# A change to a kernel

A Trainium2 kernel in raw Bass. Each change is traced through the code before it is run; then its result is given, and at the end why.

## The kernel

This version passes the check below.

~~~python
import concourse.bass as bass
from concourse import mybir
from contextlib import ExitStack
def gated_cross_attention_ffn(
    nc: bass.Bass,
    x: bass.AP,
    ctx_2048: bass.AP,
    mask_BxS2_bk0: bass.AP,
    g_xattn: bass.AP,
    g_ffn: bass.AP,
    w_gating: bass.AP,
    w_linear: bass.AP,
    out: bass.AP,
):
    f32, f32r = mybir.dt.float32, mybir.dt.float32r
    bf16, f8 = mybir.dt.bfloat16, mybir.dt.float8e4
    u8, u16 = mybir.dt.uint8, mybir.dt.uint16
    ALU = mybir.AluOpType
    ACT = mybir.ActivationFunctionType
    B, S, D = x.shape
    K = ctx_2048.shape[1]
    HID = w_gating.shape[2]
    P = 128
    KD = D // P
    QT = S // P
    J = B * QT
    NF = K // P
    NT = NF + 1
    TAIL = K - NF * P
    TPAD = TAIL + TAIL % 2
    KPAD = NF * P + TPAD
    GT = 4
    NG = (NT + GT - 1) // GT
    BANK = 512
    CF = (NG - 1) * KD + 1
    HT = HID // P
    HALF = BANK
    NH = B * S // HALF
    WC = 6
    RING = 3
    EPS = 1e-5
    SCALE = float(D) ** -0.5
    NEG = 1e30
    x_v = x.rearrange("b (q p) d -> p (b q) d", p=P)
    out_v = out.rearrange("b (q p) d -> (b q) p d", p=P)
    def c_fills(b):
        return [("C", b, i) for i in range(CF)]
    order = c_fills(0)[:4] + [("X", 0)] + c_fills(0)[4:] + [("R", 0)]
    for b in range(B):
        j = QT * b
        if b == 0:
            order += [("S", j, g) for g in range(NG)] + [("M", j)] + [("X", i) for i in range(1, B)] + [("E", j)]
        else:
            p = j - 1
            order += [("S", j, 0), ("S", j, 1), ("T", p, 0), ("S", j, 2), ("T", p, 1), ("S", j, 3), ("M", j),
                      ("T", p, 2), ("V", p, 0), ("T", p, 3), ("E", j), ("V", p, 1), ("V", p, 2), ("V", p, 3), ("A", p)]
        n = j + 1
        order += [("S", n, 0), ("S", n, 1), ("T", j, 0), ("S", n, 2), ("T", j, 1), ("S", n, 3), ("M", n), ("V", j, 0)]
        if b + 1 < B:
            c = c_fills(b + 1)
            order += [c[0], ("T", j, 2), c[1], ("E", n), ("V", j, 1), ("T", j, 3), c[2]]
            order += [("L", b - 1)] if b >= 1 else []
            order += [("V", j, 2), c[3], c[4]]
            order += [("N", b - 1)] if b >= 1 else []
            order += [("V", j, 3), c[5], c[6], ("R", b + 1), ("A", j)]
        else:
            order += [("T", j, 2), ("E", n), ("V", j, 1), ("T", j, 3), ("L", b - 1), ("V", j, 2), ("N", b - 1),
                      ("V", j, 3), ("A", j)]
        order += [("W", i) for i in range(QT * b, min(QT * b + QT, WC))]
    h = [("H", i) for i in range(NH * HT)]
    y = [("Y", i) for i in range(J)]
    p = J - 1
    order += [("T", p, 0), h[0], ("T", p, 1), h[1], ("V", p, 0), ("T", p, 2), ("V", p, 1), ("T", p, 3), ("V", p, 2),
              ("V", p, 3), ("A", p), h[2], h[3], h[4], h[5], ("L", B - 1), h[6], h[7], ("N", B - 1),
              h[8], h[9], y[0], h[10], h[11], y[1], h[12], h[13], h[14], h[15]] + y[2:]
    fills = [s for s in order if s[0] in "XCTN"]
    at = {f: i for i, f in enumerate(fills)}
    at_hi = {f: i for i, f in enumerate(f for f in fills if f[0] != "N")}
    with ExitStack() as stack:
        def sb(name, shape, dt):
            return stack.enter_context(nc.sbuf_tensor(name, shape, dt))
        def ps(name, shape, dt):
            return stack.enter_context(nc.psum_tensor(name, shape, dt))
        def sem(name):
            return stack.enter_context(nc.semaphore(name))
        cn = [sb(f"cn{i}", [P, NT, D], f32) for i in range(2)]
        chl = [sb(f"chl{i}", [P, NT, 2 * D], f32r) for i in range(2)]
        cT_hi = sb("cT_hi", [P, KD, KPAD], f32r)
        cT_lo = sb("cT_lo", [P, KD, KPAD], f32r)
        sp = sb("sp", [P, 2, KPAD], f32)
        pT_hi = sb("pT_hi", [P, NT, P], f32r)
        pT_lo = sb("pT_lo", [P, NT, P], f32r)
        mrow = sb("mrow", [P, 2, K], u8)
        bias = sb("bias", [P, 2, K], bf16)
        xs = sb("xs", [P, J, D], f32)
        xT_hi = sb("xT_hi", [P, J, KD, P], f32r)
        xT_lo = sb("xT_lo", [P, J, KD, P], f32r)
        xn2 = sb("xn2", [P, QT, D], f32)
        x2T = sb("x2T", [P, KD, B * S], f8)
        ws = sb("ws", [P, 2, HID], f32)
        wc = sb("wc", [P, 2, HID], bf16)
        wq = sb("wq", [P, WC, HID], bf16)
        act = sb("act", [P, NH, HT, HALF], f8)
        xn = act[:, :, :, :].rearrange("p a b c -> p (a b c)").bitcast(f32).rearrange("p (j d) -> p j d", j=J)
        gate = sb("gate", [P, 2, HALF], bf16)
        ident = sb("ident", [P, P], f32)
        half_pow = sb("half_pow", [P, J], f32)
        st = sb("st", [P, J, 6], f32)
        mv = sb("mv", [P, J, 2], f32)
        ve = sb("ve", [P, J], f32)
        rstd = sb("rstd", [P, J], f32)
        st2 = sb("st2", [P, J, 6], f32)
        mv2 = sb("mv2", [P, J, 2], f32)
        ve2 = sb("ve2", [P, J], f32)
        rstd2 = sb("rstd2", [P, J], f32)
        graw = sb("graw", [P, 2], f32)
        tg = sb("tg", [P, 2], f32)
        mx = sb("mx", [P, J], f32)
        nb = sb("nb", [P, J], f32)
        vt = sb("vt", [P, J], f32)
        rs = sb("rs", [P, J], f32)
        ri = sb("ri", [P, J], f32)
        fo = sb("fo", [P, J], f32)
        w1 = wq[:, 0:4, :].rearrange("p (g k) h -> p g k h", g=2)
        w2 = wq[:, 4:6, :].rearrange("p c (t d) -> p (c t) d", d=D)
        scores = ps("scores", [P, NG, BANK], f32)
        ring = [ps(f"ring{i}", [P, BANK], f32) for i in range(RING)]
        pv = ps("pv", [P, BANK], f32)
        spare = [(at[("N", B - 1)] + i) % RING for i in range(RING)]
        hbanks = [(scores[:, 0, :], scores[:, 1, :]), (scores[:, 2, :], scores[:, 3, :]), (ring[spare[1]][:, :], pv[:, :])]
        ybank = [ring[spare[0]], ring[spare[2]]]
        def pair(i):
            return (hbanks[i], None) if i < 2 else (hbanks[(i - 2) % 3], None if i == 4 else i - 2 if i < 4 else i - 3)
        x_in = [sem("x_in0"), sem("x_in1")]
        g_in = sem("g_in")
        c_in = [[sem(f"c_in{i}{g}") for g in range(NG)] for i in range(2)]
        m_in = [sem("m_in0"), sem("m_in1")]
        w_in = [sem("w_in0"), sem("w_in1")]
        pad_zero = sem("pad_zero")
        ident_ready = sem("ident_ready")
        pool_link = sem("pool_link")
        dve_link = sem("dve_link")
        tg_ready = sem("tg_ready")
        var_ready = sem("var_ready")
        rstd_ready = sem("rstd_ready")
        xn_ready = sem("xn_ready")
        bias_ready = sem("bias_ready")
        c_hi = sem("c_hi")
        c_lo = sem("c_lo")
        filled = sem("filled")
        hi_ready = sem("hi_ready")
        freed = sem("freed")
        scored = sem("scored")
        masked = sem("masked")
        nb_ready = sem("nb_ready")
        exp_ready = sem("exp_ready")
        pv_done = sem("pv_done")
        pv_used = sem("pv_used")
        var2_ready = sem("var2_ready")
        rstd2_ready = sem("rstd2_ready")
        xn2_ready = sem("xn2_ready")
        wc_ready = sem("wc_ready")
        w_ready = sem("w_ready")
        h_full = sem("h_full")
        gate_ready = sem("gate_ready")
        act_ready = sem("act_ready")
        y_full = sem("y_full")
        y_added = sem("y_added")
        out_done = sem("out_done")
        def group(g):
            return (GT * g, min(GT * g + GT, NF), P) if g < NG - 1 else (NF, NT, TAIL)
        def split_out(f, hi):
            if f[0] == "X":
                t = xT_hi if hi else xT_lo
                return t[:, QT * f[1]:QT * (f[1] + 1), :, :].rearrange("p q k n -> p (q k n)"), (P, BANK)
            if f[0] == "T":
                t = pT_hi if hi else pT_lo
                t0, t1, parts = group(f[2])
                return t[0:parts, t0:t1, :].rearrange("p t n -> p (t n)"), (parts, (t1 - t0) * P)
            t = cT_hi if hi else cT_lo
            g, k = divmod(f[2], KD)
            if g < NG - 1:
                return t[:, k, BANK * g:BANK * (g + 1)], (P, BANK)
            return t[:, :, NF * P:KPAD], (P, KD * TPAD)
        def bank_view(f, size):
            v = ring[at[f] % RING][0:size[0], 0:size[1]]
            return v.rearrange("p (k n) -> p k n", k=KD) if f[0] == "C" and f[2] == CF - 1 else v
        block = stack.enter_context(nc.Block())
        @block.sync
        def _(sp_eng):
            def load_ctx(b):
                if b >= 2:
                    sp_eng.wait_ge(filled, at[("C", b - 2, CF - 1)] + 1)
                    sp_eng.wait_ge(c_lo, NG * (b - 1))
                rows = ctx_2048[b, 0:NF * P, :].rearrange("(p t) d -> p t d", t=NF)
                for g in range(NG - 1):
                    t0, t1, _ = group(g)
                    sp_eng.dma_start(cn[b % 2][:, t0:t1, :], rows[:, t0:t1, :]).then_inc(c_in[b % 2][g], 16)
                if b == 0:
                    sp_eng.wait_ge(pad_zero, 2)
                sp_eng.dma_start(cn[b % 2][0:TAIL, NF, :], ctx_2048[b, NF * P:K, :]).then_inc(c_in[b % 2][NG - 1], 16)
            def load_mask(b):
                if b >= 2:
                    sp_eng.wait_ge(bias_ready, b - 1)
                sp_eng.dma_start(mrow[:, b % 2, :], mask_BxS2_bk0[b:b + 1, :].broadcast_to([P, K])).then_inc(m_in[b % 2], 16)
            def load_w(i):
                if i >= 2:
                    sp_eng.wait_ge(w_ready, i - 1)
                if i < 4:
                    src = w_gating[i // KD, P * (i % KD):P * (i % KD + 1), :]
                    dst = ws[:, i % 2, :]
                else:
                    src = w_linear[(i - 4) * HID // 2:(i - 3) * HID // 2, :].rearrange("(t p) d -> p t d", p=P)
                    dst = ws[:, i % 2, :].rearrange("p (t d) -> p t d", d=D)
                sp_eng.dma_start(dst, src).then_inc(w_in[i % 2], 16)
            load_ctx(0)
            load_mask(0)
            sp_eng.dma_start(xs[:, QT:J, :], x_v[:, QT:J, :]).then_inc(x_in[1], 16)
            load_ctx(1)
            load_mask(1)
            load_w(0)
            load_w(1)
            load_ctx(2)
            load_mask(2)
            load_w(2)
            load_w(3)
            load_ctx(3)
            load_mask(3)
            load_w(4)
            load_w(5)
            for j in range(J):
                sp_eng.wait_ge(y_added, j + 1)
                sp_eng.dma_start(out_v[j], xs[:, j, :]).then_inc(out_done, 16)
            sp_eng.wait_ge(out_done, 16 * J)
        @block.gpsimd
        def _(pool):
            links = [0]
            def link(ins):
                links[0] += 1
                ins.then_inc(pool_link, 1)
                pool.wait_ge(pool_link, links[0])
            def mask_bias(b):
                pool.wait_ge(m_in[b % 2], 16 * (b // 2 + 1))
                if b >= 2:
                    pool.wait_ge(masked, QT * (b - 1))
                nc.gpsimd.tensor_scalar(bias[:, b % 2, 0:NF * P].rearrange("p (t k) -> p t k", t=NF),
                                        mrow[:, b % 2, 0:NF * P].rearrange("p (k t) -> p t k", t=NF),
                                        NEG, -NEG, ALU.mult, ALU.add)
                nc.gpsimd.tensor_scalar(bias[:, b % 2, NF * P:K], mrow[:, b % 2, NF * P:K],
                                        NEG, -NEG, ALU.mult, ALU.add).then_inc(bias_ready, 1)
            def ctx_lo(b):
                for g in range(NG):
                    t0, t1, parts = group(g)
                    pool.wait_ge(c_hi, NG * b + g + 1)
                    if g == NG - 1:
                        pool.wait_ge(c_lo, NG * b + g)
                    nc.gpsimd.tensor_tensor(chl[b % 2][0:parts, t0:t1, D:2 * D], cn[b % 2][0:parts, t0:t1, :],
                                            chl[b % 2][0:parts, t0:t1, 0:D].bitcast(f32), ALU.subtract).then_inc(c_lo, 1)
                pool.wait_ge(c_lo, NG * (b + 1))
            def round_w(i):
                pool.wait_ge(wc_ready, i + 1)
                link(nc.gpsimd.tensor_tensor(ws[:, i % 2, :], ws[:, i % 2, :], wc[:, i % 2, :], ALU.add))
                nc.gpsimd.tensor_tensor(wq[:, i, :], ws[:, i % 2, :], wc[:, i % 2, :], ALU.subtract).then_inc(w_ready, 1)
            link(nc.gpsimd.memset(ident[:], 0.0))
            nc.gpsimd.affine_select(out=ident[:], in_=ident[:], compare_op=ALU.not_equal, fill=1.0, base=0,
                                    pattern=[[-1, P]], channel_multiplier=1).then_inc(ident_ready, 1)
            link(nc.gpsimd.memset(half_pow[:], -0.5))
            pool.wait_ge(var_ready, 1)
            nc.gpsimd.tensor_tensor(rstd[:, 0:QT], ve[:, 0:QT], half_pow[:, 0:QT], ALU.pow).then_inc(rstd_ready, 1)
            mask_bias(0)
            ctx_lo(0)
            pool.wait_ge(var_ready, 2)
            nc.gpsimd.tensor_tensor(rstd[:, QT:J], ve[:, QT:J], half_pow[:, QT:J], ALU.pow).then_inc(rstd_ready, 1)
            mask_bias(1)
            for b in range(B):
                if b >= 1:
                    pool.wait_ge(var2_ready, QT * b)
                    j = QT * (b - 1)
                    nc.gpsimd.tensor_tensor(rstd2[:, j:j + QT], ve2[:, j:j + QT], half_pow[:, 0:QT],
                                            ALU.pow).then_inc(rstd2_ready, 1)
                if b + 1 < B:
                    ctx_lo(b + 1)
                    if b + 2 < B:
                        mask_bias(b + 2)
                    round_w(QT * b)
                    round_w(QT * b + 1)
            pool.wait_ge(var2_ready, J)
            nc.gpsimd.tensor_tensor(rstd2[:, J - QT:J], ve2[:, J - QT:J], half_pow[:, 0:QT], ALU.pow).then_inc(rstd2_ready, 1)
        @block.scalar
        def _(actor):
            def fill_hi(f):
                actor.wait_ge(filled, at[f] + 1)
                dst, size = split_out(f, True)
                nc.scalar.activation(dst, bank_view(f, size), ACT.Copy).then_inc(hi_ready, 1)
            def ctx_hi(b):
                if b >= 2:
                    actor.wait_ge(pv_done, QT * (b - 1))
                for g in range(NG):
                    t0, t1, parts = group(g)
                    actor.wait_ge(c_in[b % 2][g], 16 * (b // 2 + 1))
                    nc.scalar.activation(chl[b % 2][0:parts, t0:t1, 0:D], cn[b % 2][0:parts, t0:t1, :],
                                         ACT.Copy).then_inc(c_hi, 1)
            def exp(j):
                actor.wait_ge(nb_ready, j + 1)
                nc.scalar.activation(sp[:, j % 2, 0:K], sp[:, j % 2, 0:K], ACT.Exp, bias=nb[:, j:j + 1],
                                     scale=SCALE, accum_out=rs[:, j:j + 1]).then_inc(exp_ready, 1)
            actor.dma_start(graw[:, 0:1], g_xattn.rearrange("(a b) -> a b", a=1).broadcast_to([P, 1])).then_inc(g_in, 16)
            actor.dma_start(graw[:, 1:2], g_ffn.rearrange("(a b) -> a b", a=1).broadcast_to([P, 1])).then_inc(g_in, 16)
            actor.dma_start(xs[:, 0:QT, :], x_v[:, 0:QT, :]).then_inc(x_in[0], 16)
            actor.wait_ge(g_in, 32)
            nc.scalar.activation(tg[:], graw[:], ACT.Tanh).then_inc(tg_ready, 1)
            def gelu(i):
                actor.wait_ge(h_full, i + 1)
                if i >= 2:
                    actor.wait_ge(act_ready, i - 1)
                nc.scalar.activation(gate[:, i % 2, :], pair(i)[0][0],
                                     ACT.Gelu_apprx_tanh).then_inc(gate_ready, 1)
            for s in order:
                if s[0] in "XCT":
                    fill_hi(s)
                elif s[0] == "E":
                    exp(s[1])
                elif s[0] == "R":
                    ctx_hi(s[1])
                elif s[0] == "H":
                    gelu(s[1])
        @block.vector
        def _(dve):
            links = [0]
            def link(ins):
                links[0] += 1
                ins.then_inc(dve_link, 1)
                dve.wait_ge(dve_link, links[0])
            def stats(tiles, src, st_, mv_, ve_, ready):
                for j in tiles:
                    last = nc.vector.bn_stats(st_[:, j, :], src[:, j, :])
                link(last)
                for j in tiles:
                    last = nc.vector.bn_aggr(mv_[:, j, :], st_[:, j, :])
                link(last)
                a, z = tiles[0], tiles[-1] + 1
                nc.vector.tensor_scalar(ve_[:, a:z], mv_[:, a:z, 1], EPS, None, ALU.add).then_inc(ready, 1)
            def normed(j):
                nc.vector.tensor_scalar(xn[:, j, :], xs[:, j, :], mv[:, j, 0:1], rstd[:, j:j + 1],
                                        ALU.subtract, ALU.mult).then_inc(xn_ready, 1)
            def fill_lo(f):
                dve.wait_ge(hi_ready, at_hi[f] + 1)
                dst, size = split_out(f, False)
                hi, _ = split_out(f, True)
                nc.vector.tensor_tensor(dst, bank_view(f, size), hi.bitcast(f32), ALU.subtract).then_inc(freed, 1)
            def mask_max(j):
                b = j // QT
                dve.wait_ge(scored, j + 1)
                dve.wait_ge(bias_ready, b + 1)
                if j >= 2:
                    dve.wait_ge(filled, at[("T", j - 2, NG - 1)] + 1)
                nc.vector.tensor_tensor_reduce(
                    out=sp[:, j % 2, 0:K], in0=scores[:, :, :].rearrange("p a b -> p (a b)")[:, 0:K],
                    in1=bias[:, b % 2, :], scale=1.0, scalar=-3e38, op0=ALU.add, op1=ALU.max,
                    accum_out=mx[:, j:j + 1]).then_inc(masked, 1)
                dve.wait_ge(masked, j + 1)
                nc.vector.tensor_scalar(nb[:, j:j + 1], mx[:, j:j + 1], -SCALE, None, ALU.mult).then_inc(nb_ready, 1)
            def add_attention(j):
                if j == 0:
                    dve.wait_ge(tg_ready, 1)
                nc.vector.tensor_scalar(vt[:, j:j + 1], mx[:, j:j + 1], -0.5 * NEG, tg[:, 0:1],
                                        ALU.is_gt, ALU.mult)
                dve.wait_ge(exp_ready, j + 1)
                link(nc.vector.reciprocal(ri[:, j:j + 1], rs[:, j:j + 1]))
                link(nc.vector.tensor_tensor(fo[:, j:j + 1], ri[:, j:j + 1], vt[:, j:j + 1], ALU.mult))
                dve.wait_ge(pv_done, j + 1)
                link(nc.vector.scalar_tensor_tensor(out=xs[:, j, :], in0=pv[:, D:2 * D], scalar=fo[:, j:j + 1],
                                                    in1=xs[:, j, :], op0=ALU.mult, op1=ALU.add))
                nc.vector.scalar_tensor_tensor(out=xs[:, j, :], in0=pv[:, 0:D], scalar=fo[:, j:j + 1],
                                               in1=xs[:, j, :], op0=ALU.mult, op1=ALU.add).then_inc(pv_used, 1)
                dve.wait_ge(pv_used, j + 1)
                stats([j], xs, st2, mv2, ve2, var2_ready)
            def normed2(b):
                dve.wait_ge(rstd2_ready, b + 1)
                if b >= 1:
                    dve.wait_ge(filled, at[("N", b - 1)] + 1)
                for q in range(QT):
                    j = QT * b + q
                    nc.vector.tensor_scalar(xn2[:, q, :], xs[:, j, :], mv2[:, j, 0:1], rstd2[:, j:j + 1],
                                            ALU.subtract, ALU.mult).then_inc(xn2_ready, 1)
            def to_e4m3(b):
                f = ("N", b)
                dve.wait_ge(filled, at[f] + 1)
                nc.vector.tensor_copy(x2T[:, :, S * b:S * (b + 1)],
                                      ring[at[f] % RING][:, :].rearrange("p (k n) -> p k n", k=KD),
                                      saturate=False).then_inc(freed, 1)
            def w_grid(i):
                dve.wait_ge(w_in[i % 2], 16 * (i // 2 + 1))
                if i >= 2:
                    dve.wait_ge(w_ready, i - 1)
                top = ws[:, i % 2, :].bitcast(u16).rearrange("p (n two) -> p n two", two=2)[:, :, 1]
                link(nc.vector.tensor_scalar(wc[:, i % 2, :].bitcast(u16), top, 0x7F80, None, ALU.bitwise_and))
                nc.vector.tensor_scalar(wc[:, i % 2, :], wc[:, i % 2, :], 2.0 ** -6, 1.5 * 2.0 ** 20,
                                        ALU.max, ALU.mult).then_inc(wc_ready, 1)
            def hidden(i):
                dve.wait_ge(gate_ready, i + 1)
                nc.vector.tensor_tensor(act[:, i // HT, i % HT, :], pair(i)[0][1], gate[:, i % 2, :],
                                        ALU.mult, saturate=False).then_inc(act_ready, 1)
            nc.vector.memset(cn[0][64:96, NF, :], 0.0).then_inc(pad_zero, 1)
            nc.vector.memset(cn[1][64:96, NF, :], 0.0).then_inc(pad_zero, 1)
            def add_ffn(j):
                dve.wait_ge(y_full, j + 1)
                nc.vector.scalar_tensor_tensor(out=xs[:, j, :], in0=ybank[j % 2][:, 0:D], scalar=tg[:, 1:2],
                                               in1=xs[:, j, :], op0=ALU.mult, op1=ALU.add).then_inc(y_added, 1)
            dve.wait_ge(x_in[0], 16)
            stats(list(range(QT)), xs, st, mv, ve, var_ready)
            for s in order:
                if s[0] in "XCT":
                    if s == ("C", 0, 2):
                        dve.wait_ge(rstd_ready, 1)
                        for j in range(QT):
                            normed(j)
                    if s == ("X", 1):
                        dve.wait_ge(rstd_ready, 2)
                        for j in range(QT, J):
                            normed(j)
                    fill_lo(s)
                elif s[0] == "N":
                    to_e4m3(s[1])
                elif s[0] == "M":
                    if s[1] == 0:
                        dve.wait_ge(x_in[1], 16)
                        stats(list(range(QT, J)), xs, st, mv, ve, var_ready)
                    mask_max(s[1])
                elif s[0] == "A":
                    add_attention(s[1])
                elif s[0] == "L":
                    normed2(s[1])
                elif s[0] == "W":
                    w_grid(s[1])
                elif s[0] == "H":
                    hidden(s[1])
                elif s[0] == "Y":
                    add_ffn(s[1])
        @block.tensor
        def _(pe):
            def fill(f):
                n = at[f]
                if n >= RING:
                    pe.wait_ge(freed, n - RING + 1)
                bank = ring[n % RING]
                if f[0] == "X":
                    pe.wait_ge(xn_ready, QT * (f[1] + 1))
                    todo = [(bank[:, (KD * q + k) * P:(KD * q + k + 1) * P], xn[:, QT * f[1] + q, k * P:(k + 1) * P], P)
                            for q in range(QT) for k in range(KD)]
                elif f[0] == "N":
                    pe.wait_ge(xn2_ready, QT * (f[1] + 1))
                    todo = [(bank[:, (QT * k + q) * P:(QT * k + q + 1) * P], xn2[:, q, k * P:(k + 1) * P], P)
                            for k in range(KD) for q in range(QT)]
                elif f[0] == "T":
                    j, g = f[1], f[2]
                    pe.wait_ge(exp_ready, j + 1)
                    t0, t1, parts = group(g)
                    todo = [(bank[0:parts, (t - t0) * P:(t - t0 + 1) * P], sp[:, j % 2, t * P:t * P + parts], P)
                            for t in range(t0, t1)]
                else:
                    b, (g, k) = f[1], divmod(f[2], KD)
                    pe.wait_ge(c_in[b % 2][g], 16 * (b // 2 + 1))
                    if g < NG - 1:
                        todo = [(bank[:, t * P:(t + 1) * P], cn[b % 2][:, GT * g + t, k * P:(k + 1) * P], P)
                                for t in range(GT)]
                    else:
                        todo = [(bank[:, k * TPAD:(k + 1) * TPAD], cn[b % 2][0:TPAD, NF, k * P:(k + 1) * P], TPAD)
                                for k in range(KD)]
                for dst, src, parts in todo:
                    last = nc.tensor.transpose(dst, src, ident[0:parts, 0:parts])
                last.then_inc(filled, 1)
            def score(j, g):
                b = j // QT
                if g == 0:
                    if j >= 1:
                        pe.wait_ge(masked, j)
                    pe.wait_ge(freed, at[("X", b)] + 1)
                need = at[("C", b, min(KD * g + KD - 1, CF - 1))]
                pe.wait_ge(freed, need + 1)
                n = min(BANK, KPAD - BANK * g)
                dst, cols = scores[:, g, 0:n], slice(BANK * g, BANK * g + n)
                for k in range(KD):
                    nc.tensor.matmul(dst, xT_hi[:, j, k, :], cT_hi[:, k, cols], start=(k == 0), stop=False)
                    nc.tensor.matmul(dst, xT_hi[:, j, k, :], cT_lo[:, k, cols], start=False, stop=False)
                    last = nc.tensor.matmul(dst, xT_lo[:, j, k, :], cT_hi[:, k, cols], start=False,
                                            stop=(k == KD - 1))
                if g == NG - 1:
                    last.then_inc(scored, 1)
            def weigh(j, g):
                b = j // QT
                if g == 0 and j >= 1:
                    pe.wait_ge(pv_used, j)
                pe.wait_ge(freed, at[("T", j, g)] + 1)
                pe.wait_ge(c_lo, NG * b + g + 1)
                t0, t1, parts = group(g)
                for t in range(t0, t1):
                    if t > 0:
                        nc.tensor.matmul(pv[:, 0:D], pT_lo[0:parts, t, :], chl[b % 2][0:parts, t, 0:D],
                                         start=False, stop=False)
                    last = nc.tensor.matmul(pv[:, :], pT_hi[0:parts, t, :], chl[b % 2][0:parts, t, :],
                                            start=(t == 0), stop=(t == NT - 1))
                    if t == 0:
                        nc.tensor.matmul(pv[:, 0:D], pT_lo[0:parts, t, :], chl[b % 2][0:parts, t, 0:D],
                                         start=False, stop=False)
                if g == NG - 1:
                    last.then_inc(pv_done, 1)
            def hidden(i):
                if i == 0:
                    pe.wait_ge(w_ready, WC)
                if i % HT == 0:
                    last_n = ("N", (i // HT + 1) * HALF // S - 1)
                    pe.wait_ge(freed, at[last_n] + 1)
                banks, before = pair(i)
                if before is not None:
                    pe.wait_ge(act_ready, before + 1)
                elif i < 2:
                    pe.wait_ge(masked, J)
                else:
                    pe.wait_ge(pv_used, J)
                    pe.wait_ge(freed, at[("T", J - 1, NG - 1)] + 1)
                tokens = slice(HALF * (i // HT), HALF * (i // HT + 1))
                for part in range(2):
                    for k in range(KD):
                        last = nc.tensor.matmul(banks[part],
                                                w1[:, part, k, P * (i % HT):P * (i % HT + 1)],
                                                x2T[:, k, tokens], start=(k == 0), stop=(k == KD - 1))
                last.then_inc(h_full, 1)
            def project(j):
                half, q = divmod(j, HALF // P)
                if j < 2:
                    pe.wait_ge(freed, len(fills))
                else:
                    pe.wait_ge(y_added, j - 1)
                pe.wait_ge(act_ready, HT * (half + 1))
                for t in range(HT):
                    last = nc.tensor.matmul(ybank[j % 2][:, 0:D], act[:, half, t, P * q:P * (q + 1)], w2[:, t, :],
                                            start=(t == 0), stop=(t == HT - 1))
                last.then_inc(y_full, 1)
            pe.wait_ge(ident_ready, 1)
            for _ in range(12):
                nc.tensor.transpose(pv[:, 0:P], ident[:], ident[:])
            for s in order:
                if s[0] in "XCTN":
                    fill(s)
                elif s[0] == "S":
                    score(s[1], s[2])
                elif s[0] == "V":
                    weigh(s[1], s[2])
                elif s[0] == "H":
                    hidden(s[1])
                elif s[0] == "Y":
                    project(s[1])
_INS = ['x', 'ctx_2048', 'mask_BxS2_bk0', 'g_xattn', 'g_ffn', 'L0_ffn_w_gating', 'L0_ffn_w_linear']
_OUTS = [((4, 256, 256), 'float32')]
def kernel(**inputs):
    import numpy as _np
    import concourse.bacc as _bacc
    from concourse import mybir as _mybir
    from concourse.bass_utils import run_bass_kernel_spmd as _run
    nc = _bacc.Bacc("TRN2", target_bir_lowering=False, num_devices=1)
    arrays, args = {}, []
    for name in _INS:
        a = _np.ascontiguousarray(inputs[name])
        arrays[f"in_{name}_dram"] = a
        args.append(nc.dram_tensor(f"in_{name}_dram", a.shape, _mybir.dt.from_np(a.dtype), kind="ExternalInput").ap())
    for i, (shape, dtype) in enumerate(_OUTS):
        dt = _mybir.dt.from_np(_np.dtype(dtype))
        args.append(nc.dram_tensor(f"out_{i}_dram", shape, dt, kind="ExternalOutput").ap())
    gated_cross_attention_ffn(nc, *args)
    r = _run(nc, [arrays], core_ids=[0])
    got = tuple(r.results[0][f"out_{i}_dram"] for i in range(len(_OUTS)))
    return got[0]
~~~

## The check

Each version is built for the chip and then run in the instruction-level simulator with its race detector on. The run must end, and the outputs must be finite and agree with the reference within bounds. A version can fail by a data race, a semaphore race, a deadlock, NaN or inf, wrong values, a read of memory that it has not written, or a refusal by the build. The simulator fills memory that was never written with NaN and refuses most reads of bytes that still belong to an earlier tile.

## Change 1, to the kernel above

~~~diff
--- before.py
+++ after.py
@@ -45,11 +45,12 @@
     out_v = out.rearrange("b (q p) d -> (b q) p d", p=P)
     def c_fills(b):
         return [("C", b, i) for i in range(CF)]
-    order = c_fills(0)[:4] + [("X", 0)] + c_fills(0)[4:] + [("R", 0)]
+    c = c_fills(0)
+    order = [c[0], c[1], ("X", 0), c[2], c[3], ("S", 0, 0), c[4], c[5], ("S", 0, 1), c[6], ("S", 0, 2), ("S", 0, 3), ("R", 0)]
     for b in range(B):
         j = QT * b
         if b == 0:
-            order += [("S", j, g) for g in range(NG)] + [("M", j)] + [("X", i) for i in range(1, B)] + [("E", j)]
+            order += [("M", j)] + [("X", i) for i in range(1, B)] + [("E", j)]
         else:
             p = j - 1
             order += [("S", j, 0), ("S", j, 1), ("T", p, 0), ("S", j, 2), ("T", p, 1), ("S", j, 3), ("M", j),
@@ -213,6 +214,7 @@
                     src = w_linear[(i - 4) * HID // 2:(i - 3) * HID // 2, :].rearrange("(t p) d -> p t d", p=P)
                     dst = ws[:, i % 2, :].rearrange("p (t d) -> p t d", d=D)
                 sp_eng.dma_start(dst, src).then_inc(w_in[i % 2], 16)
+            sp_eng.dma_start(xs[:, 0:QT, :], x_v[:, 0:QT, :]).then_inc(x_in[0], 16)
             load_ctx(0)
             load_mask(0)
             sp_eng.dma_start(xs[:, QT:J, :], x_v[:, QT:J, :]).then_inc(x_in[1], 16)
@@ -268,9 +270,9 @@
             pool.wait_ge(var_ready, 1)
             nc.gpsimd.tensor_tensor(rstd[:, 0:QT], ve[:, 0:QT], half_pow[:, 0:QT], ALU.pow).then_inc(rstd_ready, 1)
             mask_bias(0)
-            ctx_lo(0)
             pool.wait_ge(var_ready, 2)
             nc.gpsimd.tensor_tensor(rstd[:, QT:J], ve[:, QT:J], half_pow[:, QT:J], ALU.pow).then_inc(rstd_ready, 1)
+            ctx_lo(0)
             mask_bias(1)
             for b in range(B):
                 if b >= 1:
@@ -306,7 +308,6 @@
                                      scale=SCALE, accum_out=rs[:, j:j + 1]).then_inc(exp_ready, 1)
             actor.dma_start(graw[:, 0:1], g_xattn.rearrange("(a b) -> a b", a=1).broadcast_to([P, 1])).then_inc(g_in, 16)
             actor.dma_start(graw[:, 1:2], g_ffn.rearrange("(a b) -> a b", a=1).broadcast_to([P, 1])).then_inc(g_in, 16)
-            actor.dma_start(xs[:, 0:QT, :], x_v[:, 0:QT, :]).then_inc(x_in[0], 16)
             actor.wait_ge(g_in, 32)
             nc.scalar.activation(tg[:], graw[:], ACT.Tanh).then_inc(tg_ready, 1)
             def gelu(i):
~~~

### Trace

1. Hunks in order.
   - Order head: the first batch becomes c0, c1, X0, c2, c3, S00, c4, c5, S01, c6, S02, S03, R0. This changes the `at`/`at_hi` numbers, the ring slots and the program order on PE, ACT and DVE.
   - `b == 0` branch: the S list is dropped there, since it is now in the head.
   - Sync: the load of `xs[:, 0:QT, :]`, signalling `x_in[0]`, is added ahead of `load_ctx(0)`.
   - Pool: `ctx_lo(0)` moves below the wait on `var_ready` 2 and the second `rstd` pow.
   - Scalar: its copy of the `x_in[0]` load is removed.

2. Sizes. D=256 gives KD=2, and S=256 gives QT=2, J=8. NG=4 and CF=3*2+1=7, so c0..c6 are all used once and S00..S03 once each. `c` is rebound inside the later loop before use, so the new top-level name harms nothing. The fill count is unchanged, and the entries after the first eight keep their positions.

3. New fill numbers: c0=0, c1=1, X0=2, c2=3, c3=4, c4=5, c5=6, c6=7. Before, c2=2, c3=3 and X0=4. Ring slots are 0,1,2,0,1,2,0,1, and the PE takes slot n after `freed` reaches n-2. All of these numbers derive from one list, so the three engines agree on them.

4. Moved x load. Is `x_in[0]` still raised once? The sync queue issues it first, with nothing ahead of it, and `.then_inc(x_in[0], 16)` is met by DVE's `dve.wait_ge(x_in[0], 16)`. The scalar copy is gone, so there is exactly one increment source. The sync queue reaches its `pad_zero` wait after that; DVE issues those two memsets before its `x_in[0]` wait, which closes this one.

5. Pool move. Does `var_ready` 2 depend on `c_lo` from batch 0? DVE raises it in the branch for `("M", 0)`, before `mask_max(0)`, and nothing ahead of that in DVE's list waits on `c_lo`. The PE reads `c_lo` only in `weigh`, later. No cycle arises from this hunk by itself.

6. Scores moved early. S00 needs `freed` at `at[("X",0)]+1`=3 and at c1+1=2; S01 needs c3, S02 needs c5, S03 needs c6. Each of those fills precedes its score in the list. S00 stands after c3 and needs no later fill.

7. Now X0 at its new place. Who writes `xn` before the PE reads it? The PE's fill has `pe.wait_ge(xn_ready, QT * (f[1] + 1))`, which is `xn_ready` >= 2 for X0. The only increments come from `normed(j)`. DVE calls it for j=0,1 under `if s == ("C", 0, 2)`, and for j=2..7 under `if s == ("X", 1)`. The diff leaves both conditions alone. In the old list c2 came ahead of X0; now it follows.

8. Run DVE by hand. `stats` over tiles 0,1 completes. c0: `fill_lo` waits `hi_ready` 1, then frees slot 0. c1: waits `hi_ready` 2, then frees slot 1. X0: not equal to `("C", 0, 2)`, nor to `("X", 1)`, so it goes straight to `fill_lo`, which issues `dve.wait_ge(hi_ready, at_hi[f] + 1)`, that is `hi_ready` >= 3.

9. Run ACT. c0 and c1 raise `hi_ready` to 2. X0: `actor.wait_ge(filled, at[f] + 1)` asks for `filled` >= 3.

10. Run PE. The transposes of c0 and c1 raise `filled` to 2. X0 is n=2, below RING, so no `freed` wait; then it asks for `xn_ready` >= 2 while the value is 0.

11. Close the loop. DVE waits for ACT's third `hi_ready`, ACT waits for PE's third `filled`, and PE waits for the two `normed` increments that DVE issues only at c2, its next entry. Each is a wait in that engine's own instruction stream, and the Trainium skill has each engine run its own stream and meet the others only through semaphores. Could another engine raise any of the three? `hi_ready` comes only from ACT, `filled` only from PE and `xn_ready` only from DVE. The pool's `rstd_ready` 1 arrives but no one is reading it. The cycle is certain.

12. Could something fail earlier? Before the stop, PE writes ring slots 0 and 1 only, ACT and DVE read each in turn behind `filled` and `hi_ready`, and `xs[:, 0:QT, :]` is read behind `x_in[0]`. No new operand shape or memory space was introduced, so a build refusal has no source in the diff.

13. Weighing: the stall on X0 is reached on every schedule, before any score is computed or output stored. The forecast is a deadlock among PE, ACT and DVE, with the pool then held at `var_ready` 2 as a consequence.

Verdict before the run: it deadlocks (chance of passing: 2 in 100).

### Result

The version deadlocked.

~~~text
DeadlockException: Deadlock detected!
simulate(): machine quiescent with 41 timeline(s) still parked — deadlock:
  core 0 I-123: parked on SemWait { wait: SyncWait { sync_type: semaphore, id: 120, ant_name: Some("var_ready"), wait_mode: sem_ge_imm, wait_value: Some(2), wait_reg: None }, receive_overhead_ns: 35 }
  core 0 I-218: parked on SemWait { wait: SyncWait { sync_type: semaphore, id: 126, ant_name: Some("filled"), wait_mode: sem_ge_imm, wait_value: Some(3), wait_reg: None }, receive_overhead_ns: 8 }
[cut]
~~~

## Trying a fix

Step 11 of the trace found this fault. The parked wait for `filled` 3 is ACT's for X0 at fill number 2; `var_ready` 2 is the pool's consequent wait. DVE's guard still names `("C", 0, 2)`, whereas `("X", 0)` is the consumer of those `normed` tiles.

~~~diff
--- before.py
+++ after.py
@@ -413,5 +413,5 @@
             for s in order:
                 if s[0] in "XCT":
-                    if s == ("C", 0, 2):
+                    if s == ("X", 0):
                         dve.wait_ge(rstd_ready, 1)
                         for j in range(QT):
~~~

DVE now raises `xn_ready` to 2 before its wait for `hi_ready` 3. Its own wait for `rstd_ready` 1 needs only `var_ready` 1, raised by the first `stats`, so no new cycle forms. The second `var_ready` increment still comes at the M0 entry, and the second `rstd_ready` increment after it. Early scores touch their own banks and wait for `freed` 3, 5, 7 and 8. The remaining risk is a race hidden by the early stop, such as one from the pool move. Chance of passing: 93 in 100.

The patched version passed the check.

The run confirms that the deadlock is gone with every hunk of the change kept; it was not run on a chip. It tested no hunk alone, so neither the moved x load nor the moved `ctx_lo(0)` is proven by itself. The patch cures the fault: it adds no wait and gives up no part of the change. The guard could also have named `("C", 0, 0)` or `("C", 0, 1)`, since both come before X0.

## Why change 1 failed

In an in-order stream, an increment that other engines need before they can answer must stand before the stream's own wait on that answer, unless another source raises it. That follows from the code's waits. Until the change, `c[2]` preceded `("X", 0)` in `order`, so `normed` ran first though no line tied it to X0. The Trainium skill, under debugging hangs, lists unsatisfiable semaphore waits as a usual cause, so a chip should hang too (not run).

The trace in hindsight. The forecast was right, by the real cause. Steps 7 to 11 decided it, and they hold.

Step 12's "PE writes ring slots 0 and 1 only" holds for the ring, but the step leaves out the 12 warm-up transposes, which write `pv[:, 0:P]`.

The result agrees with steps 9 and 13. The patched version keeps the moved x load, the moved `ctx_lo(0)` and the early scores, and still raises `var_ready` 2 at `("M", 0)`. So steps 4, 5 and 6 are borne out together for the check. The length of `ctx_2048` is not printed; NG=4 in step 2 can be read from the kernel's own `order`, which names score groups 0 to 3 and fills `c[0]` to `c[6]`.

To carry over. When entries of a shared schedule list are reordered, look for side work keyed on one named entry, such as `if s == ("C", 0, 2):`, and check that it still comes before the entry whose wait it satisfies.
